# A change to a kernel

A Trainium2 kernel in raw Bass. Each change is traced through the code before it is run; then its result is given, and at the end why.

## The inputs

The reference program's inputs, by name, type and shape:

~~~text
x: float32 [6250, 256]
src: int32 [206250]
dst: int32 [206250]
L0_gnn_W0: float32 [256, 256]
L0_gnn_b0: float32 [256]
L0_gnn_g0: float32 [256]
L0_gnn_bt0: float32 [256]
L0_gnn_W1: float32 [256, 256]
L0_gnn_b1: float32 [256]
L0_gnn_g1: float32 [256]
L0_gnn_bt1: float32 [256]
L0_ffn_gate_w: float32 [256, 16]
L0_ffn_gate_b: float32 [16]
L0_ffn_w1: float32 [16, 256, 512]
L0_ffn_b1: float32 [16, 512]
L0_ffn_w2: float32 [16, 512, 256]
L0_ffn_b2: float32 [16, 256]
L0_ffn_gamma: float32 [256]
L0_ffn_beta: float32 [256]
~~~

## The kernel

This version passes the check below. Parts that the changes do not touch are left out, as marked.

~~~python
from contextlib import ExitStack, contextmanager
import numpy as np
import concourse.bass as bass
from concourse import mybir
F32 = mybir.dt.float32
F32R = mybir.dt.float32r
BF16 = mybir.dt.bfloat16
FP16 = mybir.dt.float16
I32 = mybir.dt.int32
U32 = mybir.dt.uint32
U8 = mybir.dt.uint8
ALU = mybir.AluOpType
ACT = mybir.ActivationFunctionType
AX = mybir.AxisListType
P = 128
N = 6250
D = 256
NT = -(-N // P)
NPAD = NT * P
LAST = N - (NT - 1) * P
E = 206250
ROWS = -(-E // (P * P))
# ... lines 23 to 25 left out
BD = 2
SLOTS = P
REAL = SLOTS - BD
WIN = 8
BW = WIN // BD
WSLOTS = 3 * P
WT = 7
NBLK = WT * P * BW
KEYS = NT * BD
# ... lines 35 to 38 left out
NE = 16
FF = 512
# ... lines 41 to 44 left out
class Chain:
    def __init__(self, engine, sem):
        self.engine, self.sem, self.n = engine, sem, 0
    def __call__(self, ins):
        self.later(ins)
        self.engine.wait_ge(self.sem, self.n)
# ... lines 51 to 56 stand in the diff
            return ctx.enter_context(nc.sbuf_tensor(name, shape, dt))
        def ps(name, shape):
            return ctx.enter_context(nc.psum_tensor(name, shape, F32))
# ... lines 60 to 67 stand in the diff
        row_i = sb("row_i", [P, WT, P], I32)
        cnt = sb("cnt", [P, WT], F32)
        win_start, win_start_i = sb("win_start", [P, WT], F32), sb("win_start_i", [P, WT], I32)
        win_i = sb("win_i", [P, WT, WSLOTS], I32)
        sub = sb("sub", [P, WT, BW], F32)
        start_i = sb("start_i", [P, WT, BW], I32)
# ... lines 74 to 100 stand in the diff
                sp.dma_start(m.codes.rearrange("(p c) -> p c", p=P), dst_i[:]).then_inc(s_codes, 16)
                sp.wait_ge(s_deg, 1)
                sp.dma_start(m.deg.rearrange("(w p d) -> p w d", p=P, d=WIN), deg[:]).then_inc(s_degd, 16)
# ... lines 104 to 113 stand in the diff
                    act.activation(lo[:, w % 2, :, :], lo_i[:, w, :, :], ACT.Copy).then_inc(s_lo, 1)
                    if w >= 1:
                        act.wait_ge(s_lo_t, w)
                        act.activation(block_columns(m.loT, w - 1), lt[(w - 1) % 2][:].rearrange("p (j b) -> p j b", j=BW), ACT.Copy).then_inc(s_ev2, 1)
                act.wait_ge(s_lo_t, WT)
                act.activation(block_columns(m.loT, WT - 1), lt[(WT - 1) % 2][:].rearrange("p (j b) -> p j b", j=BW), ACT.Copy).then_inc(s_ev2, 1)
# ... lines 120 to 130 stand in the diff
                for w in range(WT):
                    pool.iota(code[:, w, :, REAL:SLOTS], pattern=[[loop * BD, BW], [loop, BD]], base=loop * P * WIN * w,
                              channel_multiplier=loop * WIN).then_inc(s_const, 1)
                rows = m.codes.rearrange("(r c) -> r c", c=P)
                edges = m.codes.rearrange("(e o) -> e o", o=1)
                pool.wait_ge(s_codes, 16)
                pool.wait_ge(s_row, 1)
# ... lines 138 to 144 left out
                for w in range(WT):
                    pool.wait_ge(s_start, w + 1)
                    for j in range(BW):
                        pool.indirect_dma_start(out=code[:, w, j, 0:REAL], out_offset=None, in_=edges,
                                                in_offset=bass.IndirectOffsetOnAxis(ap=start_i[:, w, j:j + 1], axis=0)).then_inc(s_slots[w], 16)
            @block.vector
# ... lines 151 to 170 stand in the diff
                step(dve.tensor_scalar(row_i[:], row_i[:], CODE, None, ALU.arith_shift_right))
                for w in range(WT):
                    step(dve.tensor_scalar(below[:, 0:P], row_i[:, w, :], first[:, w, 0:1], 0.0, ALU.is_lt, ALU.add,
                                           accum_out=cnt[:, w:w + 1]))
                step(dve.scalar_tensor_tensor(out=win_start[:], in0=rowf[:], scalar=float(P), in1=cnt[:], op0=ALU.mult, op1=ALU.add))
                dve.tensor_copy(win_start_i[:], win_start[:]).then_inc(s_win, 1)
                step(dve.memset(sub[:], 0.0))
                for w in range(WT):
# ... lines 179 to 186 stand in the diff
                    dve.wait_ge(s_key_t, w + 1)
                    dve.tensor_scalar(block_columns(m.keyT, w), pt[w % 2][:].rearrange("p (j b) -> p j b", j=BW), 500.0, None,
                                      ALU.min).then_inc(s_ev, 1)
                for w in range(WT):
                    q = w % 2
                    dve.wait_ge(s_slots[w], 16 * BW)
# ... lines 193 to 211 stand in the diff
                                       accum_out=sums[:, 1:2]))
# ... lines 213 to 230 stand in the diff
                    if w >= 2:
                        pe.wait_ge(s_ev2, w - 1)
                    for j in range(BW):
                        last = pe.transpose(lt[w % 2][:, j * P:(j + 1) * P], lo[:, w % 2, j, :], m.ident[:])
                    last.then_inc(s_lo_t, 1)
                    pe.wait_ge(s_keys, w + 1)
                    if w >= 2:
                        pe.wait_ge(s_ev, w - 1)
                    for j in range(BW):
# ... lines 240 to 246 stand in the diff
    def __init__(self, nc):
        self.nc, self.live = nc, []
    def __call__(self, name):
# ... lines 250 to 255 left out
def wait(engine, sem, value):
    if not isinstance(value, int) or value > 0:
        engine.wait_ge(sem, value)
def for_tiles(engine, body, total, unroll, first=None):
    first = unroll if first is None else first
# ... lines 261 to 269 left out
def dis_stage(nc, m):
    with ExitStack() as ctx:
        deg = ctx.enter_context(nc.sbuf_tensor("deg_rows", [NT, P], F32))
        root = ctx.enter_context(nc.sbuf_tensor("deg_root", [NT, P], F32))
        pt = ctx.enter_context(nc.psum_tensor("dis_ps", [P, NT], F32))
# ... lines 275 to 278 left out
            def _(sp):
                sp.dma_start(deg[:], m.deg[0:NPAD].rearrange("(t p) -> t p", p=P)).then_inc(s_in, 16)
            @block.scalar
            def _(act):
                act.wait_ge(s_in, 16)
                act.activation(root[:], deg[:], ACT.Sqrt).then_inc(s_root, 1)
            @block.vector
            def _(dve):
                dve.wait_ge(s_root, 1)
                dve.reciprocal(deg[:], root[:]).then_inc(s_inv, 1)
                dve.wait_ge(s_t, 1)
                dve.tensor_copy(m.dis[:], pt[:]).then_inc(s_done, 1)
            @block.tensor
            def _(pe):
                pe.wait_ge(s_inv, 1)
                pe.transpose(pt[:], deg[:], m.ident[0:NT, 0:NT]).then_inc(s_t, 1)
def project_pe(pe, t, r, m, s, w):
    pe.wait_ge(s.lhs, t + 1)
    wait(pe, s.hf, t - 1)
    for k in range(2):
        last = pe.matmul(s.hp_ps[r % 2][:, 0:D], s.lhs_t[r % 2][:, k, :], w[:, k, :], start=(k == 0), stop=(k == 1))
# ... lines 300 to 311 left out
def project_buffers(ctx, nc, m, tag):
    def sem(name):
        return m.sem(f"{name}{tag}")
    s = Names()
    s.lhs_t = [ctx.enter_context(nc.sbuf_tensor(f"lhs{tag}{i}", [P, 2, P], F32)) for i in range(2)]
# ... lines 317 to 325 left out
    RING = 4
    with ExitStack() as ctx:
        sem = m.sem
        def sb(name, shape, n):
            return [ctx.enter_context(nc.sbuf_tensor(f"{name}{i}", shape, F32)) for i in range(n)]
# ... lines 331 to 336 left out
        s_w, s_st, s_mv, s_root, s_rstd, s_xn, s_tr, s_zero, s_seen = (sem(n) for n in (
            "w0_in", "ln0_stats_ready", "ln0_mv_ready", "ln0_root_ready", "ln0_rstd_ready", "xn_ready", "xt_ready", "x_tail_zeroed", "ln0_stats_seen"))
# ... lines 339 to 422 left out
    def sem(name):
        return m.sem(f"{name}{tag}")
# ... lines 425 to 430 left out
    s.bias = bias
# ... lines 432 to 452 left out
        last = pe.transpose(s.zt_ps[r][:, c * P:(c + 1) * P], s.z_t[r][:, c * P:(c + 1) * P], m.ident[:])
# ... lines 454 to 467 left out
    at = t * size if isinstance(t, int) else engine.snap(engine.to_reg(t * size), min_val=0, max_val=store.shape[0] - size)
# ... lines 469 to 471 left out
    return value if isinstance(value, int) else engine.snap(engine.to_reg(value), min_val=0, max_val=1 << 20)
def tail_store(sp, t, r, m, s):
    at = tile_at(sp, m.zT, t, D, F32)
# ... lines 475 to 480 left out
    RING = 2
# ... lines 482 to 485 left out
        sem = m.sem
# ... lines 487 to 603 left out
            def _(pool):
                pool.memset(zero[:], 0.0).then_inc(s_zero, 1)
                pool.wait_ge(s_zero, 1)
                for g in range(MT // ROUND):
                    pool.dma_start(m.rows[g * ROUND * P:(g + 1) * ROUND * P, :].rearrange("(p n) d -> p n d", p=P),
                                   zero[:].unsqueeze(1).to_broadcast([P, ROUND, D])).then_inc(s_zeroed, 16)
                pool.wait_ge(s_zeroed, 16 * (MT // ROUND))
# ... lines 611 to 616 left out
    RING = 4
    with ExitStack() as ctx:
        def sb(name, shape, dt):
            return ctx.enter_context(nc.sbuf_tensor(name, shape, dt))
# ... lines 621 to 630 left out
            def _(sp):
                with when(sp, m, BAD):
                    sp.dma_start(code[:], m.codes.rearrange("(p c) -> p c", p=P)).then_inc(s_in, 16)
# ... lines 634 to 650 left out
            def _(pe):
                with when(pe, m, BAD):
                    def count(t, r, u):
                        pe.wait_ge(s_one, t + 1)
                        pe.matmul(total[:], lo1[r][:], hi1[r][:], start=isinstance(t, int) and t == 0,
                                  stop=isinstance(t, int) and t == CH - 1).then_inc(s_used, 1)
                    for_slots(pe, count, CH, RING)
            @block.scalar
            def _(act):
                with when(act, m, BAD):
                    act.wait_ge(s_used, CH)
                    act.activation(root[:], total[:], ACT.Sqrt, bias=m.ones[:, 0:1]).then_inc(s_root, 1)
def any_sums(nc, m, tag, bias):
    RING = 4
    with ExitStack() as ctx:
        def sb(name, shape, n, dt=F32):
            return [ctx.enter_context(nc.sbuf_tensor(f"{name}{tag}{i}", shape, dt)) for i in range(n)]
        def sem(name):
            return m.sem(f"{name}{tag}")
# ... lines 670 to 673 left out
        diag, equal = sb("any_diag", [P, P], 2), sb("any_equal", [P, P], 2)
        h_rows, sums, new = sb("any_h_rows", [P, D], RING), sb("any_sums", [P, D], RING), sb("any_new", [P, D], RING)
# ... lines 676 to 678 left out
        s_edges, s_split, s_row, s_now, s_diag, s_dst, s_equal, s_part, s_new, s_seen, s_seen2 = (sem(n) for n in (
            "any_edges_in", "any_edges_split", "any_row_ready", "any_now_ready", "any_diag_ready", "any_dst_rows_ready", "any_equal_ready",
            "any_part_ready", "any_new_ready", "any_rows_may_load", "any_sums_may_load"))
        s_stored = [sem(f"any_row_stored{i}_") for i in range(2)]
        s_h, s_old, s_sent = ([sem(f"{n}{i}_") for i in range(RING)] for n in ("any_h_rows_in", "any_sums_in", "any_sums_stored"))
# ... lines 684 to 761 left out
            def _(act):
                with when(act, m, BAD):
                    for_slots(act, lambda t, r, u: tail_relu(act, t, r, u, m, s), NT, 2)
# ... lines 765 to 790 left out
        s_mv, s_root, s_dve = (m.sem(n + tag) for n in ("bn_mv_ready", "bn_root_ready", "bn_step"))
# ... lines 792 to 804 left out
            def _(act):
                act.wait_ge(s_mv, 1)
                act.activation(root[:], mv[:, :, 1], ACT.Sqrt, bias=m.eps[:, 0:1]).then_inc(s_root, 1)
def load_zt(sp, t, r, u, m, zt, s_in, s_free, free):
    at = tile_at(sp, m.zT, t, D, F32)
# ... lines 810 to 812 left out
    RING = 4
# ... lines 814 to 818 left out
        s_w, s_half = m.sem("w1_in"), m.sem("lhs_half_ready")
        with nc.Block() as block:
            @block.sync
            def _(sp):
                sp.dma_start(w[:], w_dram.rearrange("(k p) n -> p k n", p=P)).then_inc(s_w, 16)
                for_slots(sp, lambda t, r, u: load_zt(sp, t, r, u, m, zt, s_in, s.h, t - RING + 1), NT, RING)
# ... lines 825 to 836 left out
            def _(pe):
                pe.wait_ge(s_w, 16)
                def tile(t, r, u):
                    pe.wait_ge(s_half, t + 1)
                    project_pe(pe, t, r, m, s, w)
                for_slots(pe, tile, NT, RING)
# ... lines 843 to 871 left out
        sem = m.sem
# ... lines 873 to 902 left out
                    def step(t, r, u, prod, tail):
                        if not isinstance(t, int) or t + 2 < NT:
                            load(t + 2, r)
                        if tail:
                            tail_store(sp, t - 1, 1 - r, m, s)
# ... lines 908 to 914 left out
                    def step(t, r, u, prod, tail):
                        if tail:
                            tail_add(dve, t - 1, 1 - r, m, s)
                        if not isinstance(t, int) or t + 1 < NT:
                            widen(dve, t + 1, 1 - r, u + r, 0, SPLIT, s_v)
                        if tail:
                            tail_stats(dve, t - 1, 1 - r, m, s, LAST if isinstance(t, int) and t - 1 == NT - 1 else P)
# ... lines 922 to 926 left out
                    def step(t, r, u, prod, tail):
                        if tail:
                            tail_low(act, t - 1, 1 - r, m, s)
                        if not isinstance(t, int) or t + 1 < NT:
                            widen(act, t + 1, 1 - r, u + r, SPLIT, NT, s_a)
                        if tail:
                            tail_relu(act, t - 1, 1 - r, u + (r - 1), m, s)
# ... lines 934 to 953 left out
def gate_stage(nc, m, x, gate_w, gate_b, beta, ew1):
    RING = 4
    with ExitStack() as ctx:
        sem = m.sem
        def sb(name, shape, dt=F32):
            return ctx.enter_context(nc.sbuf_tensor(name, shape, dt))
# ... lines 960 to 981 left out
        (s_w, s_zero, s_zn, s_zb, s_x1, s_st, s_seen, s_mv, s_root, s_rstd, s_xn, s_xt, s_xc, s_g, s_lg) = (sem(n) for n in (
            "gate_w_in", "x_gate_tail_zeroed", "zn_ready", "z_back", "x1_ready", "ln1_stats_ready", "ln1_stats_seen", "ln1_mv_ready",
            "ln1_root_ready", "ln1_rstd_ready", "xn1_ready", "xn1_transposed", "xn1_t_copied", "gate_ready", "logit_ready"))
# ... lines 985 to 994 left out
        with nc.Block() as block:
# ... lines 996 to 1009 left out
                def step(t, r, u):
                    if has(t, -3):
                        load(t + 3, (r + 3) % 4, u)
                    if has(t, 2):
                        at = tile_at(sp, m.x1b, t - 2, D, F32)
                        sp.wait_ge(s_x1b, t - 1)
                        sp.dma_start(at, x1b[r % 2][:]).then_inc(s_x1o[r % 2], 16)
# ... lines 1017 to 1024 left out
                def step(t, r, u):
                    if has(t, 1):
                        q = (r + 1) % 2
                        pool.wait_ge(s_x1, t)
                        wait(pool, s_x1o[q], 16 * (2 * u + (r - 1) // 2))
                        pool.sem_inc(s_seen2, 1)
                        pool.tensor_tensor(x1b[q][:], x1[(r + 3) % RING][:], bet[:], ALU.add).then_inc(s_x1b, 1)
# ... lines 1032 to 1059 left out
            def _(pe):
# ... lines 1061 to 1068 left out
                def step(t, r, u):
# ... lines 1070 to 1077 left out
                    if has(t, 4):
# ... lines 1079 to 1081 left out
                        for c in range(2):
                            last = pe.matmul(gps[q][:, 0:NE], xnT[q][:, c, :], gw[:, c, :], start=(c == 0), stop=(c == 1))
# ... lines 1084 to 1118 left out
def at_tile(t, lag):
    return slice(t + lag, t + lag + 1) if isinstance(t, int) else bass.ds(t + lag, 1)
def route_stage(nc, m):
    TE = NT * NE
    HALF = TE // 2
    with ExitStack() as ctx:
        sem = m.sem
        def sb(name, shape, dt=F32):
            return ctx.enter_context(nc.sbuf_tensor(name, shape, dt))
        rank_i, rank = sb("rank_i", [P, NE], I32), sb("rank", [P, NE])
        tile_i, tile_f = sb("tile_i", [1, MT], I32), sb("tile_f", [1, MT])
        below, all_ones = sb("below_diag", [P, P], BF16), sb("all_ones", [P, P], BF16)
        valid = sb("valid", [P, NT])
        rest, score = sb("rest", [P, NT, NE]), sb("score", [P, NT, NE])
        one = [sb(f"one{i}", [P, NT, NE]) for i in range(2)]
        both, place = sb("both", [P, NT, NE], BF16), sb("place", [P, NT, NE])
# ... lines 1135 to 1138 left out
        end = [sb(f"end{i}", [P, NE]) for i in range(2)]
# ... lines 1140 to 1144 left out
        tot = ctx.enter_context(nc.psum_tensor("total_ps", [P, 2, 512], F32))
        s_pool, s_ready, s_dve, s_oh, s_mm, s_diff, s_e = (sem(n) for n in (
            "route_pool_step", "route_constants", "route_step", "one_hots_ready", "ranks_ready", "gap_ready", "exp_ready"))
        with nc.Block() as block:
            @block.gpsimd
            def _(pool):
                step = Chain(pool, s_pool)
                pool.iota(rank_i[:], pattern=[[-1, NE]], base=NE, channel_multiplier=0).then_inc(s_ready, 1)
                pool.iota(tile_i[:], pattern=[[1, MT]], base=0, channel_multiplier=0).then_inc(s_ready, 1)
                step(pool.memset(below[:], 1.0))
                pool.memset(all_ones[:], 1.0).then_inc(s_ready, 1)
                pool.affine_select(out=below[:], in_=below[:], compare_op=ALU.is_gt, fill=0.0, base=0,
                                   pattern=[[1, P]], channel_multiplier=-1).then_inc(s_ready, 1)
# ... lines 1158 to 1163 stand in the diff
                wide = [P, NT, NE]
                dve.wait_ge(s_ready, 5)
                step(dve.tensor_copy(rank[:], rank_i[:]))
                step(dve.tensor_copy(tile_f[:], tile_i[:]))
# ... lines 1168 to 1222 left out
            def _(act):
                act.wait_ge(s_diff, 1)
                act.activation(m.weight[1][:], m.weight[1][:], ACT.Exp).then_inc(s_e, 1)
            @block.tensor
            def _(pe):
                pe.wait_ge(s_oh, 1)
                for c in range(2):
                    part = both[:].rearrange("p t e -> p (t e)")[:, c * HALF:(c + 1) * HALF]
                    pe.matmul(pre[:, c, 0:HALF], below[:], part, start=True, stop=True)
                    last = pe.matmul(tot[:, c, 0:HALF], all_ones[:], part, start=True, stop=True)
                last.then_inc(s_mm, 1)
def scatter_stage(nc, m, eb1, ew2, eb2):
    RING = 4
    with ExitStack() as ctx:
# ... lines 1237 to 1263 stand in the diff
                    wait(act, s_sent[r], 32 * u)
                    act.activation(xn[r][:].unsqueeze(1), m.xn[:, at_tile(t, 0), :], ACT.Copy).then_inc(s_in, 1)
                for k in range(4):
                    act.dma_start(m.ew2[:, k, :, :], ew2[:, k * P:(k + 1) * P, :].rearrange("e p f -> p e f")).then_inc(s_w, 16)
                for_slots(act, copy, NT, RING)
                act.wait_ge(m.s_weights, 32)
# ... lines 1270 to 1295 stand in the diff
                    pool.wait_ge(s_at, 2 * (t + 1))
                    pool.sem_inc(s_seen, 1)
                    for k in range(2):
                        pool.indirect_dma_start(out=m.rows, out_offset=bass.IndirectOffsetOnAxis(ap=at[k][r][0:n, :], axis=0),
                                                in_=xn[r][0:n, :], in_offset=None).then_inc(s_sent[r], 16)
                for_slots(pool, send, NT, RING)
                for r in range(RING):
                    pool.wait_ge(s_sent[r], 32 * ((NT + RING - 1 - r) // RING))
def expert_stage(nc, m):
    RING = 2
    with ExitStack() as ctx:
        sem = m.sem
        def sb(name, shape, n, dt=F32):
            return [ctx.enter_context(nc.sbuf_tensor(f"{name}{i}", shape, dt)) for i in range(n)]
        def ps(name):
            return [ctx.enter_context(nc.psum_tensor(f"{name}{i}", [P, 512], F32)) for i in range(2)]
# ... lines 1312 to 1319 stand in the diff
            rounds = (MT - 8) // 4
            with engine.Fori(0, rounds) as i:
                for k in range(4):
# ... lines 1323 to 1327 left out
        with nc.Block() as block:
            @block.sync
            def _(sp):
                rows, ys = m.rows.rearrange("n d -> (n d)").bitcast(U8), m.ys.rearrange("n d -> (n d)").bitcast(U8)
                def load(t, r):
                    at = tile_at(sp, rows, t, D, F32)
# ... lines 1334 to 1337 left out
                def step(t, r, u):
                    if has(t, -2):
                        load(t + 2, (r + 2) % 4)
                    if has(t, 3):
                        q = (r + 1) % 4
                        at = tile_at(sp, ys, t - 3, D, F32)
                        sp.wait_ge(s_yc, t - 2)
                        sp.dma_start(at, ye[q][:]).then_inc(s_out[q], 16)
# ... lines 1346 to 1349 left out
            def _(pe):
                def step(t, r, u):
                    if has(t, 0):
                        pe.wait_ge(s_in[r], 16 * (u + 1))
                        wait(pe, s_xc, t - 1)
                        for c in range(2):
# ... lines 1356 to 1362 stand in the diff
                        last.then_inc(s_ht, 1)
                    if has(t, 1):
# ... lines 1365 to 1375 stand in the diff
                        e = pe.value_load(m.expert[0:1, at_tile(t, -3)], min_val=0, max_val=NE - 1)
                        pe.wait_ge(s_hc, t - 2)
                        wait(pe, s_yc, t - 4)
                        pe.matmul(yps[q][:, 0:D], m.pick[:, bass.ds(e, 1), :].rearrange("k o n -> k (o n)"), m.eb2[:], start=True, stop=False)
                        for k in range(4):
                            last = pe.matmul(yps[q][:, 0:D], hT[q][:, k, :], m.ew2[:, k, bass.ds(e, 1), :].rearrange("p o f -> p (o f)"),
# ... lines 1382 to 1385 left out
            def _(act):
                def step(t, r, u):
                    if has(t, 0):
                        act.wait_ge(s_xt, t + 1)
                        wait(act, s_h, t - 1)
                        act.activation(xT[r % 2][:].rearrange("p c n -> p (c n)"), xps[r % 2][:, 0:D], ACT.Copy).then_inc(s_xc, 1)
                    if has(t, 1):
# ... lines 1393 to 1407 stand in the diff
                        wait(dve, s_out[q], 16 * (u if r == 3 else u - 1))
                        dve.tensor_copy(ye[q][:], yps[q % 2][:, 0:D]).then_inc(s_yc, 1)
                steps(dve, step)
def combine_stage(nc, m, gamma, out):
    RING = 4
    with ExitStack() as ctx:
        sem = m.sem
        def sb(name, shape, n, dt=F32):
            return [ctx.enter_context(nc.sbuf_tensor(f"{name}{i}", shape, dt)) for i in range(n)]
        gam = ctx.enter_context(nc.sbuf_tensor("gamma_sb", [P, D], F32))
        y1, y2, x1, res = (sb(n, [P, D], RING) for n in ("y1_", "y2_", "x1_beta_c", "res"))
        at = [sb(f"from{k}_", [P, 1], RING, I32) for k in range(2)]
# ... lines 1420 to 1423 left out
        s_at, s_seen, s_part, s_y, s_st, s_seen2, s_mv, s_root, s_rstd, s_scaled, s_res = (sem(n) for n in (
# ... lines 1425 to 1435 left out
        with nc.Block() as block:
# ... lines 1437 to 1463 left out
                def step(t, r, u):
                    if has(t, 0):
                        pool.wait_ge(s_at, 2 * (t + 1))
                        wait(pool, s_y, t - RING + 1)
                        pool.sem_inc(s_seen, 1)
                        for k, y in enumerate((y1, y2)):
                            pool.indirect_dma_start(out=y[r][:], out_offset=None, in_=m.ys,
                                                    in_offset=bass.IndirectOffsetOnAxis(ap=at[k][r][:], axis=0)).then_inc(s_got[r], 16)
# ... lines 1472 to 1513 left out
            def _(act):
                def index(t, r, u):
                    wait(act, s_got[r], 32 * u)
                    for k in range(2):
                        act.activation(at[k][r][:], m.slot[k][:, at_tile(t, 0)], ACT.Copy).then_inc(s_at, 1)
# ... lines 1519 to 1529 left out
def program(nc, x, src, dst, w0, b0, g0, bt0, w1, b1, g1, bt1, gate_w, gate_b, ew1, eb1, ew2, eb2, gamma, beta, out):
    def dram(name, shape, dt):
        return nc.dram_tensor(name, shape, dt).ap()
    m = Names()
    m.codes = dram("edge_codes", [EPAD], I32)
    m.deg = dram("degrees", [NBLK * BD], F32)
    m.counts = dram("counts", [NT * P * NT * P], U8)
    m.zT = dram("z_t", [NT * P * D * 4], U8)
    m.x1b = dram("x1_beta_dram", [NT * P * D * 4], U8)
    m.any_h = dram("any_h_dram", [(NT + 1) * P * D * 4], U8)
# ... lines 1540 to 1546 stand in the diff
    with ExitStack() as ctx:
        def sb(name, shape, dt):
            return ctx.enter_context(nc.sbuf_tensor(name, shape, dt))
        m.iota16, m.iota4 = sb("iota16", [P, P], FP16), sb("iota4", [P, P, 4], FP16)
        m.ident, m.ones = sb("ident", [P, P], F32), sb("ones", [P, P], F32)
        m.flags = sb("flags", [P, 2], I32)
# ... lines 1553 to 1556 left out
        m.scale, m.offset = sb("bn_scale", [P, 2], F32), sb("bn_offset", [P, 2], F32)
        with nc.sbuf_tensor("keyT", [P, NBLK], FP16) as m.keyT, nc.sbuf_tensor("loT", [P, NBLK], FP16) as m.loT:
# ... lines 1559 to 1562 left out
            with nc.sbuf_tensor("h", [P, NT, 2, D], F32R) as m.h:
# ... lines 1564 to 1575 left out
        m.slot = [sb(f"slot{k}", [P, NT], I32) for k in range(2)]
        m.expert = sb("tile_expert", [1, MT], I32)
        m.xn = sb("xn_kept", [P, NT, D], F32)
        with ExitStack() as big:
# ... lines 1580 to 1591 stand in the diff
        combine_stage(nc, m, gamma, out)
def parameter_stage(nc, m, columns):
    s_in, s_eps = m.sem("parameters_in"), m.sem("eps_set")
    with nc.Block() as block:
        @block.sync
        def _(sp):
            with nc.allow_non_contiguous_dma(reason="six vectors of 256 words"):
                for t, v in columns:
                    sp.dma_start(t[:], v.rearrange("(c p) -> p c", p=P)).then_inc(s_in, 16)
            sp.wait_ge(s_in, 16 * len(columns))
        @block.vector
        def _(dve):
            dve.memset(m.eps[:], EPS).then_inc(s_eps, 1)
# ... lines 1605 to 1618 left out
~~~

## The check

Each version is built for the chip and then run in the instruction-level simulator with its race detector on. The run must end, and the outputs must be finite and agree with the reference within bounds. A version can fail by a data race, a semaphore race, a deadlock, NaN or inf, wrong values, a read of memory that it has not written, or a refusal by the build. The simulator fills memory that was never written with NaN and refuses most reads of bytes that still belong to an earlier tile. The race detector takes semaphore waits and drains, with what follows from them, as order. Queue order serves between TensorE's matmuls and transposes, except in the row-tile case below; on another engine it does not order a compute instruction's write after an earlier compute instruction's read, whatever the distance. It also counts as data races, when nothing orders them, two engines on one PSUM bank and 32-partition quadrant, reads included; two matmuls from different row tiles of one tiling mode into one bank and quadrant; and two Pool instructions in which different Q7 cores both read or both write the same 16 partitions, the cores being counted from each operand's start partition. A wait on an engine's compute instruction covers its earlier compute instructions. Most reads of SBUF or PSUM bytes last written under another tensor's name are refused, padding included.

## Change 1, to the kernel above

~~~diff
--- before.py
+++ after.py
@@ -51,6 +51,8 @@
     def later(self, ins):
         self.n += 1
         ins.then_inc(self.sem, 1)
+    def settle(self):
+        self.engine.wait_ge(self.sem, self.n)
 def edge_stage(nc, m, src, dst):
     with ExitStack() as ctx:
         def sb(name, shape, dt):
@@ -60,8 +62,10 @@
         sem = m.sem
         iota_i = sb("iota_i", [P, P], I32)
         src_i, dst_i = sb("src_i", [P, CH], I32), sb("dst_i", [P, CH], I32)
-        head_i, head = sb("head_i", [P, ROWS], I32), sb("head", [P, ROWS], F32)
-        head_diag = sb("head_diag", [P, ROWS, P], F32)
+        head_i, head = sb("head_i", [P, ROWS], I32), sb("head", [P, ROWS], FP16)
+        ident16, ones16 = sb("ident16", [P, P], FP16), sb("ones16", [P, P], FP16)
+        head_diag, heads = sb("head_diag", [P, ROWS, P], FP16), sb("heads", [P, ROWS * P], FP16)
+        window_i, window = sb("window_i", [P, WT], I32), sb("window", [P, WT], F32)
         first_i, first = sb("first_i", [P, WT, BW], I32), sb("first", [P, WT, WIN // BD], F32)
         below = sb("below", [P, ROWS * P], BF16)
         rowf, rowi = sb("rowf", [P, WT], F32), sb("rowi", [P, WT], I32)
@@ -74,27 +78,29 @@
         code = sb("code", [P, WT, BW, SLOTS], I32)
         slot_dst, hi, lo_i = (sb(n, [P, WT, BW, SLOTS], I32) for n in ("slot_dst", "hi", "lo_i"))
         dl, no_dst, key, lo = (sb(n, [P, 2, BW, SLOTS], F32) for n in ("dl", "no_dst", "key", "lo"))
-        hit = sb("hit", [P, SLOTS], BF16)
+        hit = sb("hit", [P, 2, WIN, SLOTS], BF16)
+        minus = sb("minus_128", [P, 1], F32)
         deg = sb("deg", [P, WT, WIN], F32)
         over = sb("over", [P, WT * WIN], BF16)
         sums, bad = sb("sums", [P, 2], F32), sb("bad", [P, 1], F32)
         head_ps = ps("head_ps", [P, 4, 512])
         pt = [ps(f"keys_ps{i}", [P, 512]) for i in range(2)]
         lt = [ps(f"los_ps{i}", [P, 512]) for i in range(2)]
-        (s_pads, s_src_in, s_dst_in, s_code, s_codes, s_const, s_pool, s_dve, s_diag, s_heads, s_row, s_rows, s_win, s_start, s_lo_i, s_lo,
+        (s_pads, s_pads_src, s_src_in, s_dst_in, s_code, s_codes, s_const, s_pool, s_dve, s_diag, s_heads, s_row, s_rows, s_win, s_start, s_lo_i, s_lo,
          s_keys, s_key_t, s_lo_t, s_ev, s_ev2, s_deg, s_degd, s_sums, s_total) = (sem(n) for n in (
-             "pads_set", "src_in", "dst_in", "codes_packed", "codes_stored", "constants_ready", "pool_step", "dve_step",
+             "dst_pads_set", "src_pads_set", "src_in", "dst_in", "codes_packed", "codes_stored", "constants_ready", "pool_step", "dve_step",
              "head_diagonals_ready", "heads_ready", "row_index_ready", "rows_in", "window_starts_ready", "block_starts_ready",
              "los_ready", "los_widened", "keys_ready", "keys_transposed", "los_transposed", "keys_copied", "los_copied",
              "degrees_ready", "degrees_stored", "sums_ready", "total_ready"))
+        s_heads_copied, s_dl, s_no_dst = sem("heads_copied"), sem("dl_ready"), sem("no_dst_ready")
         s_window = [sem(f"window_in{w}") for w in range(WT)]
         s_slots = [sem(f"slots_in{w}") for w in range(WT)]
         full = E // CH
-        heads = head_ps[:].rearrange("p a b -> p (a b)")[:, 0:ROWS * P]
+        head_sums = head_ps[:].rearrange("p a b -> p (a b)")[:, 0:ROWS * P]
         with nc.Block() as block:
             @block.sync
             def _(sp):
-                sp.wait_ge(s_pads, 2)
+                sp.wait_ge(s_pads, 1)
                 sp.dma_start(dst_i[0:full, :], dst[0:full * CH].rearrange("(p c) -> p c", p=full)).then_inc(s_dst_in, 16)
                 sp.dma_start(dst_i[full:full + 1, 0:E - full * CH], dst[full * CH:E].rearrange("(a c) -> a c", a=1)).then_inc(s_dst_in, 16)
                 sp.wait_ge(s_code, 1)
@@ -104,10 +110,16 @@
                 sp.wait_ge(s_degd, 16)
             @block.scalar
             def _(act):
-                act.wait_ge(s_pads, 2)
+                act.wait_ge(s_pads_src, 1)
                 act.dma_start(src_i[0:full, :], src[0:full * CH].rearrange("(p c) -> p c", p=full)).then_inc(s_src_in, 16)
                 act.dma_start(src_i[full:full + 1, 0:E - full * CH], src[full * CH:E].rearrange("(a c) -> a c", a=1)).then_inc(s_src_in, 16)
+                act.wait_ge(s_heads, 1)
+                act.activation(heads[:], head_sums, ACT.Copy).then_inc(s_heads_copied, 1)
                 for w in range(WT):
+                    act.wait_ge(s_dl, w + 1)
+                    if w >= 2:
+                        act.wait_ge(s_keys, w - 1)
+                    act.activation(no_dst[:, w % 2, :, :], dl[:, w % 2, :, :], ACT.Relu, scale=128.0, bias=minus[:, 0:1]).then_inc(s_no_dst, 1)
                     act.wait_ge(s_lo_i, w + 1)
                     if w >= 2:
                         act.wait_ge(s_lo_t, w - 1)
@@ -120,11 +132,14 @@
             @block.gpsimd
             def _(pool):
                 step = Chain(pool, s_pool)
+                pool.memset(src_i[96:P, :], 0).then_inc(s_pads_src, 1)
+                pool.wait_ge(s_pads_src, 1)
                 step(pool.memset(m.ident[:], 0.0))
                 pool.affine_select(out=m.ident[:], in_=m.ident[:], compare_op=ALU.not_equal, fill=1.0, base=0,
                                    pattern=[[-1, P]], channel_multiplier=1).then_inc(s_const, 1)
                 pool.memset(m.ones[:], 1.0).then_inc(s_const, 1)
                 pool.iota(first_i[:], pattern=[[P * WIN, WT], [BD, BW]], base=0, channel_multiplier=WIN).then_inc(s_const, 1)
+                pool.iota(window_i[:], pattern=[[P, WT]], base=0, channel_multiplier=1).then_inc(s_const, 1)
                 step(pool.iota(iota_i[:], pattern=[[1, P]], base=0, channel_multiplier=0))
                 pool.tensor_copy(m.iota16[:], iota_i[:]).then_inc(s_const, 1)
                 loop = (1 << CODE) + 1
@@ -151,20 +166,24 @@
             def _(dve):
                 step = Chain(dve, s_dve)
                 dve.memset(dst_i[96:P, :], NO_NODE).then_inc(s_pads, 1)
-                dve.memset(src_i[96:P, :], 0).then_inc(s_pads, 1)
-                dve.wait_ge(s_const, 4 + WT)
+                step.later(dve.memset(minus[:], -128.0))
+                dve.wait_ge(s_const, 5 + WT)
                 step.later(dve.tensor_copy(first[:], first_i[:]))
                 step.later(dve.tensor_copy(m.iota4[:], m.iota16[:].unsqueeze(2).to_broadcast([P, P, 4])))
+                step.later(dve.tensor_copy(window[:], window_i[:]))
+                step.later(dve.tensor_copy(ident16[:], m.ident[:]))
+                step(dve.tensor_copy(ones16[:], m.ones[:]))
                 dve.wait_ge(s_dst_in, 32)
-                step(dve.tensor_copy(head[:], dst_i[:].rearrange("p (r c) -> p r c", c=P)[:, :, 0]))
-                dve.tensor_tensor(head_diag[:], m.ident[:].unsqueeze(1).to_broadcast([P, ROWS, P]),
+                step(dve.tensor_scalar(head_i[:], dst_i[:].rearrange("p (r c) -> p r c", c=P)[:, :, 0], 3, None, ALU.arith_shift_right))
+                step(dve.tensor_copy(head[:], head_i[:]))
+                dve.tensor_tensor(head_diag[:], ident16[:].unsqueeze(1).to_broadcast([P, ROWS, P]),
                                   head[:].unsqueeze(2).to_broadcast([P, ROWS, P]), ALU.mult).then_inc(s_diag, 1)
                 dve.wait_ge(s_src_in, 32)
                 dve.scalar_tensor_tensor(out=dst_i[:], in0=dst_i[:], scalar=CODE, in1=src_i[:], op0=ALU.logical_shift_left,
                                          op1=ALU.bitwise_or).then_inc(s_code, 1)
-                dve.wait_ge(s_heads, 1)
+                dve.wait_ge(s_heads_copied, 1)
                 for w in range(WT):
-                    step(dve.tensor_scalar(below[:], heads, first[:, w, 0:1], 0.0, ALU.is_lt, ALU.add, accum_out=rowf[:, w:w + 1]))
+                    step(dve.tensor_scalar(below[:], heads[:], window[:, w:w + 1], 0.0, ALU.is_lt, ALU.add, accum_out=rowf[:, w:w + 1]))
                 step(dve.tensor_scalar(rowf[:], rowf[:], -1.0, 0.0, ALU.add, ALU.max))
                 dve.tensor_copy(rowi[:], rowf[:]).then_inc(s_row, 1)
                 dve.wait_ge(s_rows, 16 * WT)
@@ -179,8 +198,9 @@
                     dve.wait_ge(s_window[w], 16)
                     step(dve.tensor_scalar(win_i[:, w, :], win_i[:, w, :], CODE, None, ALU.arith_shift_right))
                     for j in range(1, BW):
-                        step(dve.tensor_scalar(below[:, 0:WSLOTS], win_i[:, w, :], first[:, w, j:j + 1], 0.0, ALU.is_lt, ALU.add,
+                        step.later(dve.tensor_scalar(below[:, j * WSLOTS:(j + 1) * WSLOTS], win_i[:, w, :], first[:, w, j:j + 1], 0.0, ALU.is_lt, ALU.add,
                                                accum_out=sub[:, w, j:j + 1]))
+                    step.settle()
                     step(dve.tensor_scalar(sub[:, w, :], sub[:, w, :], win_start[:, w:w + 1], None, ALU.add))
                     dve.tensor_copy(start_i[:, w, :], sub[:, w, :]).then_inc(s_start, 1)
                 def copy_keys(w):
@@ -193,19 +213,24 @@
                     dve.tensor_scalar(lo_i[:, w, :, :], code[:, w, :, :], P - 1, None, ALU.bitwise_and).then_inc(s_lo_i, 1)
                     step.later(dve.tensor_scalar(hi[:, w, :, :], code[:, w, :, :], 7, (1 << CODE - 7) - 1, ALU.arith_shift_right, ALU.bitwise_and))
                     step(dve.tensor_scalar(slot_dst[:, w, :, :], code[:, w, :, :], CODE, None, ALU.arith_shift_right))
-                    step(dve.tensor_tensor(dl[:, q, :, :], slot_dst[:, w, :, :], first[:, w, :].unsqueeze(2).to_broadcast([P, BW, SLOTS]), ALU.subtract))
-                    step.later(dve.tensor_scalar(no_dst[:, q, :, :], dl[:, q, :, :], 1.0, 128.0, ALU.is_gt, ALU.mult))
+                    if w >= 2:
+                        dve.wait_ge(s_no_dst, w - 1)
+                    dve.tensor_tensor(dl[:, q, :, :], slot_dst[:, w, :, :], first[:, w, :].unsqueeze(2).to_broadcast([P, BW, SLOTS]),
+                                      ALU.subtract).then_inc(s_dl, 1)
+                    dve.wait_ge(s_dl, w + 1)
                     if w >= 2:
                         dve.wait_ge(s_key_t, w - 1)
                     step(dve.scalar_tensor_tensor(out=key[:, q, :, :], in0=hi[:, w, :, :], scalar=float(BD), in1=dl[:, q, :, :],
                                                   op0=ALU.mult, op1=ALU.add))
-                    dve.tensor_tensor(key[:, q, :, :], key[:, q, :, :], no_dst[:, q, :, :], ALU.add).then_inc(s_keys, 1)
                     for j in range(BW):
                         for d in range(BD):
-                            step(dve.tensor_scalar(hit[:], dl[:, q, j, :], float(d), 0.0, ALU.is_equal, ALU.add,
-                                                   accum_out=deg[:, w, j * BD + d:j * BD + d + 1]))
+                            step.later(dve.tensor_scalar(hit[:, q, j * BD + d, :], dl[:, q, j, :], float(d), 0.0, ALU.is_equal, ALU.add,
+                                                         accum_out=deg[:, w, j * BD + d:j * BD + d + 1]))
+                    dve.wait_ge(s_no_dst, w + 1)
+                    dve.tensor_tensor(key[:, q, :, :], key[:, q, :, :], no_dst[:, q, :, :], ALU.add).then_inc(s_keys, 1)
                     if w >= 1:
                         copy_keys(w - 1)
+                step.settle()
                 dve.sem_inc(s_deg, 1)
                 step(dve.reduce_sum(sums[:, 0:1], deg[:].rearrange("p w d -> p (w d)"), AX.X))
                 step(dve.tensor_scalar(over[:], deg[:].rearrange("p w d -> p (w d)"), 255.0, 0.0, ALU.is_gt, ALU.add,
@@ -213,18 +238,18 @@
                 dve.sem_inc(s_sums, 1)
                 copy_keys(WT - 1)
                 dve.wait_ge(s_total, 1)
-                step(dve.tensor_scalar(bad[:], heads[:, 0:1], float(E + NBLK * BD), None, ALU.not_equal))
-                step(dve.tensor_tensor(bad[:], bad[:], heads[:, 1:2], ALU.add))
+                step(dve.tensor_scalar(bad[:], head_sums[:, 0:1], float(E + NBLK * BD), None, ALU.not_equal))
+                step(dve.tensor_tensor(bad[:], bad[:], head_sums[:, 1:2], ALU.add))
                 step(dve.tensor_scalar(m.flags[:, BAD:BAD + 1], bad[:], 0.0, None, ALU.is_gt))
                 step(dve.tensor_scalar(m.flags[:, GOOD:GOOD + 1], bad[:], 0.0, None, ALU.is_equal))
             @block.tensor
             def _(pe):
-                pe.wait_ge(s_const, 4 + WT)
+                pe.wait_ge(s_const, 5 + WT)
                 pe.wait_ge(s_diag, 1)
                 diag = head_diag[:].rearrange("p r c -> p (r c)")
                 for a in range(0, ROWS * P, 512):
                     end = min(a + 512, ROWS * P)
-                    last = pe.matmul(heads[:, a:end], m.ones[:], diag[:, a:end], start=True, stop=True)
+                    last = pe.matmul(head_sums[:, a:end], ones16[:], diag[:, a:end], start=True, stop=True)
                 last.then_inc(s_heads, 1)
                 for w in range(WT):
                     pe.wait_ge(s_lo, w + 1)
@@ -240,7 +265,7 @@
                         last = pe.transpose(pt[w % 2][:, j * P:(j + 1) * P], key[:, w % 2, j, :], m.ident[:])
                     last.then_inc(s_key_t, 1)
                 pe.wait_ge(s_sums, 1)
-                pe.matmul(heads[:, 0:2], m.ones[:], sums[:], start=True, stop=True).then_inc(s_total, 1)
+                pe.matmul(head_sums[:, 0:2], m.ones[:], sums[:], start=True, stop=True).then_inc(s_total, 1)
 def block_columns(t, w):
     return t[:, w * P * BW:(w + 1) * P * BW].rearrange("p (b j) -> p j b", j=BW)
 class Semaphores:
@@ -1158,6 +1183,10 @@
                 step(pool.memset(valid[:], 1.0))
                 pool.affine_select(out=valid[:, NT - 1:NT], in_=valid[:, NT - 1:NT], compare_op=ALU.is_gt, fill=0.0, base=LAST,
                                    pattern=[[0, 1]], channel_multiplier=-1).then_inc(s_ready, 1)
+                step(pool.memset(m.pick[:], 0.0))
+                for k in range(3):
+                    step(pool.affine_select(out=m.pick[:], in_=m.pick[:], compare_op=ALU.not_equal, fill=1.0, base=-NE * k,
+                                            pattern=[[-1, NE], [0, P]], channel_multiplier=1))
             @block.vector
             def _(dve):
                 step = Chain(dve, s_dve)
@@ -1237,27 +1266,32 @@
         sem = m.sem
         xn = [ctx.enter_context(nc.sbuf_tensor(f"xn_s{i}", [P, D], F32)) for i in range(RING)]
         at = [[ctx.enter_context(nc.sbuf_tensor(f"at{k}_{i}", [P, 1], I32)) for i in range(RING)] for k in range(2)]
-        brow = ctx.enter_context(nc.sbuf_tensor("bias_rows", [P, 96], F32))
-        bres = ctx.enter_context(nc.sbuf_tensor("bias_rest", [P, 96], F32))
-        bpart = ctx.enter_context(nc.sbuf_tensor("bias_parts", [P, 3, 96], BF16))
-        s_w, s_b, s_pick, s_dve, s_parts, s_pst, s_pin = (sem(n) for n in (
-            "expert_weights2_in", "expert_bias_in", "pick_step", "bias_step", "bias_parts_ready", "bias_parts_stored", "bias_parts_in"))
+        rows1 = ctx.enter_context(nc.sbuf_tensor("bias1_rows", [NE * FF // P, P], F32))
+        brow = ctx.enter_context(nc.sbuf_tensor("bias2_rows", [P, NE * D // P], F32))
+        bres = ctx.enter_context(nc.sbuf_tensor("bias2_rest", [P, NE * D // P], F32))
+        bpart = ctx.enter_context(nc.sbuf_tensor("bias2_parts", [P, 3, NE * D // P], BF16))
+        columns = ctx.enter_context(nc.psum_tensor("bias1_ps", [P, NE * FF // P], F32))
+        s_w, s_b, s_b1, s_col, s_b1t, s_dve, s_parts, s_pst, s_pin = (sem(n) for n in (
+            "expert_weights2_in", "bias2_in", "bias1_in", "bias1_columns_ready", "bias1_copied", "bias_step", "bias_parts_ready",
+            "bias_parts_stored", "bias_parts_in"))
         s_in = sem("rows_copied")
         s_seen = sem("send_may_start")
         s_at, s_sent = sem("at_ready"), [sem(f"rows_sent{i}") for i in range(RING)]
         with nc.Block() as block:
             @block.sync
             def _(sp):
-                sp.dma_start(brow[:, 0:64], eb1.rearrange("e f -> (e f)").rearrange("(p n) -> p n", p=P)).then_inc(s_b, 16)
-                sp.dma_start(brow[:, 64:96], eb2.rearrange("e f -> (e f)").rearrange("(p n) -> p n", p=P)).then_inc(s_b, 16)
+                sp.dma_start(rows1[:], eb1.rearrange("e (c p) -> (e c) p", p=P)).then_inc(s_b1, 16)
+                sp.dma_start(brow[:], eb2.rearrange("e f -> (e f)").rearrange("(p n) -> p n", p=P)).then_inc(s_b, 16)
                 sp.wait_ge(s_parts, 1)
                 for k in range(3):
-                    sp.dma_start(m.b1_parts[k, :].rearrange("(p n) -> p n", p=P), bpart[:, k, 0:64]).then_inc(s_pst, 16)
-                    sp.dma_start(m.b2_parts[k, :].rearrange("(p n) -> p n", p=P), bpart[:, k, 64:96]).then_inc(s_pst, 16)
-                sp.wait_ge(s_pst, 96)
-                sp.dma_start(m.eb1[:], m.b1_parts.rearrange("k (e f) -> (k e) f", e=NE)).then_inc(s_pin, 16)
+                    sp.dma_start(m.b2_parts[k, :].rearrange("(p n) -> p n", p=P), bpart[:, k, :]).then_inc(s_pst, 16)
+                sp.wait_ge(s_pst, 48)
                 sp.dma_start(m.eb2[:], m.b2_parts.rearrange("k (e f) -> (k e) f", e=NE)).then_inc(s_pin, 16)
-                sp.wait_ge(s_pin, 32)
+                sp.wait_ge(s_pin, 16)
+            @block.tensor
+            def _(pe):
+                pe.wait_ge(s_b1, 16)
+                pe.transpose(columns[:], rows1[:], m.ident[0:NE * FF // P, 0:NE * FF // P]).then_inc(s_col, 1)
             @block.scalar
             def _(act):
                 def copy(t, r, u):
@@ -1270,26 +1304,23 @@
                 act.wait_ge(s_w, 64)
             @block.vector
             def _(dve):
+                def index(t, r, u):
+                    wait(dve, s_sent[r], 32 * u)
+                    for k in range(2):
+                        dve.tensor_copy(at[k][r][:], m.slot[k][:, at_tile(t, 0)]).then_inc(s_at, 1)
+                for_slots(dve, index, NT, RING)
                 step = Chain(dve, s_dve)
-                dve.wait_ge(s_b, 32)
+                dve.wait_ge(s_col, 1)
+                dve.tensor_copy(m.b1t[:], columns[:]).then_inc(s_b1t, 1)
+                dve.wait_ge(s_b, 16)
                 step(dve.tensor_copy(bpart[:, 0, :], brow[:]))
                 step(dve.tensor_tensor(bres[:], brow[:], bpart[:, 0, :], ALU.subtract))
                 step(dve.tensor_copy(bpart[:, 1, :], bres[:]))
                 step(dve.tensor_tensor(brow[:], bres[:], bpart[:, 1, :], ALU.subtract))
                 step(dve.tensor_copy(bpart[:, 2, :], brow[:]))
                 dve.sem_inc(s_parts, 1)
-                def index(t, r, u):
-                    wait(dve, s_sent[r], 32 * u)
-                    for k in range(2):
-                        dve.tensor_copy(at[k][r][:], m.slot[k][:, at_tile(t, 0)]).then_inc(s_at, 1)
-                for_slots(dve, index, NT, RING)
             @block.gpsimd
             def _(pool):
-                step = Chain(pool, s_pick)
-                step(pool.memset(m.pick[:], 0.0))
-                for k in range(3):
-                    step(pool.affine_select(out=m.pick[:], in_=m.pick[:], compare_op=ALU.not_equal, fill=1.0, base=-NE * k,
-                                            pattern=[[-1, NE], [0, P]], channel_multiplier=1))
                 def send(t, r, u):
                     n = LAST if isinstance(t, int) and t == NT - 1 else P
                     pool.wait_ge(s_in, t + 1)
@@ -1312,8 +1343,8 @@
         xe, xT, hid, hT, ye = sb("xe", [P, D], 4), sb("xeT", [P, 2, P], 2), sb("hid", [P, FF], 2), sb("hidT", [P, 4, P], 2), sb("ye", [P, D], 4)
         xps, hps, tps, yps = ps("xe_ps"), ps("hid_ps"), ps("hidT_ps"), ps("ye_ps")
         s_in, s_out = [sem(f"xe_in{i}") for i in range(4)], [sem(f"ye_stored{i}") for i in range(4)]
-        s_xt, s_xc, s_h, s_relu, s_ht, s_hc, s_y, s_yc = (sem(n) for n in (
-            "xe_transposed", "xeT_copied", "hid_ready", "hid_relu", "hid_transposed", "hidT_copied", "ye_ready", "ye_copied"))
+        s_xt, s_xc, s_h, s_hid, s_ht, s_hc, s_y, s_yc = (sem(n) for n in (
+            "xe_transposed", "xeT_copied", "hid_ready", "hid_copied", "hid_transposed", "hidT_copied", "ye_ready", "ye_copied"))
         def steps(engine, body):
             for t in range(8):
                 body(t, t % 4, t // 4)
@@ -1356,7 +1387,7 @@
                             last = pe.transpose(xps[r % 2][:, c * P:(c + 1) * P], xe[r][:, c * P:(c + 1) * P], m.ident[:])
                         last.then_inc(s_xt, 1)
                     if has(t, 2):
-                        pe.wait_ge(s_relu, t - 1)
+                        pe.wait_ge(s_hid, t - 1)
                         wait(pe, s_hc, t - 3)
                         for c in range(4):
                             last = pe.transpose(tps[r % 2][:, c * P:(c + 1) * P], hid[r % 2][:, c * P:(c + 1) * P], m.ident[:])
@@ -1365,11 +1396,10 @@
                         q = (r + 1) % 2
                         e = pe.value_load(m.expert[0:1, at_tile(t, -1)], min_val=0, max_val=NE - 1)
                         pe.wait_ge(s_xc, t)
-                        wait(pe, s_relu, t - 2)
-                        pe.matmul(hps[q][:], m.pick[:, bass.ds(e, 1), :].rearrange("k o n -> k (o n)"), m.eb1[:], start=True, stop=False)
+                        wait(pe, s_hid, t - 2)
                         for k in range(2):
                             last = pe.matmul(hps[q][:], xT[q][:, k, :], m.ew1[:, k, bass.ds(e, 1), :].rearrange("p o f -> p (o f)"),
-                                             start=False, stop=(k == 1))
+                                             start=(k == 0), stop=(k == 1))
                         last.then_inc(s_h, 1)
                     if has(t, 3):
                         q = (r + 1) % 2
@@ -1393,15 +1423,19 @@
                         q = (r + 1) % 2
                         act.wait_ge(s_h, t)
                         wait(act, s_ht, t - 2)
-                        act.activation(hid[q][:], hps[q][:], ACT.Relu).then_inc(s_relu, 1)
+                        act.activation(hid[q][:], hps[q][:], ACT.Copy).then_inc(s_hid, 1)
                 steps(act, step)
             @block.vector
             def _(dve):
                 def step(t, r, u):
                     if has(t, 2):
+                        e = dve.value_load(m.expert[0:1, at_tile(t, -2)], min_val=0, max_val=NE - 1)
                         dve.wait_ge(s_ht, t - 1)
                         wait(dve, s_y, t - 3)
-                        dve.tensor_copy(hT[r % 2][:].rearrange("p c n -> p (c n)"), tps[r % 2][:]).then_inc(s_hc, 1)
+                        for c in range(4):
+                            last = dve.tensor_scalar(hT[r % 2][:, c, :], tps[r % 2][:, c * P:(c + 1) * P], m.b1t[:, bass.ds(e * 4 + c, 1)], 0.0,
+                                                     ALU.add, ALU.max)
+                        last.then_inc(s_hc, 1)
                     if has(t, 3):
                         q = (r + 1) % 4
                         dve.wait_ge(s_y, t - 2)
@@ -1540,7 +1574,6 @@
     m.any_sum = dram("any_sum_dram", [(NT + 1) * P * D * 4], U8)
     m.rows = dram("expert_rows", [MT * P, D], F32)
     m.ys = dram("expert_out", [MT * P, D], F32)
-    m.b1_parts = dram("b1_parts", [3, NE * FF], BF16)
     m.b2_parts = dram("b2_parts", [3, NE * D], BF16)
     m.sem = Semaphores(nc)
     m.s_weights = nc.alloc_semaphore("expert_weights_in")
@@ -1580,12 +1613,12 @@
             def big_sb(name, shape, dt):
                 return big.enter_context(nc.sbuf_tensor(name, shape, dt))
             m.ew1 = big_sb("ew1", [P, 2, NE, FF], F32)
+            m.pick = big_sb("pick", [3 * NE, NE, P], BF16)
             with nc.sbuf_tensor("logits", [P, NT, NE], F32) as m.logits:
                 gate_stage(nc, m, x, gate_w, gate_b, beta, ew1)
                 route_stage(nc, m)
             m.ew2 = big_sb("ew2", [P, 4, NE, D], F32)
-            m.eb1, m.eb2 = big_sb("eb1", [3 * NE, FF], BF16), big_sb("eb2", [3 * NE, D], BF16)
-            m.pick = big_sb("pick", [3 * NE, NE, P], BF16)
+            m.b1t, m.eb2 = big_sb("b1_columns", [P, NE * FF // P], F32), big_sb("eb2", [3 * NE, D], BF16)
             m.sem.renew()
             scatter_stage(nc, m, eb1, ew2, eb2)
             expert_stage(nc, m)
~~~

### Trace

1. Hunks in order.
 - `Chain.settle`: a bare wait at the current count.
 - `edge_stage` buffers: `head`, `head_diag`, `heads` in FP16; `ident16`, `ones16`, `window`, `minus`; `hit` becomes `[P, 2, WIN, SLOTS]`. Semaphores `s_pads_src`, `s_heads_copied`, `s_dl`, `s_no_dst`.
 - sp, act and pool: pad waits split; act copies the heads and computes `no_dst` by Relu; pool clears the `src_i` pads and makes `window_i`.
 - dve and pe: heads shifted by 3, `s_const` target 5+WT, unchained sub and hit counts, key add moved later.
 - `route_stage`: builds `m.pick`.
 - `scatter_stage`: `eb1` transposed into `m.b1t` through PSUM `columns`; dve order reversed.
 - `expert_stage`: bias and relu move from PE/ACT to DVE with a register-indexed scalar.
 - `program`: allocations move.

2. Pads. E=206250, ROWS=13. CH is in an unprinted line, but the 13 columns per 128 give 1664; then full=123 and row 123 holds 1578 words. Pool writes `src_i[96:P]`; act waits `s_pads_src` 1 before both DMAs, and dve reads after `s_src_in` 32. The memset starts at partition 96, so counted from its start core 0 writes 96-111, while core 6 writes those in the following `memset(m.ident[:])`. Is that a Pool race? `pool.wait_ge(s_pads_src, 1)` lies between the two, and the Trainium skill asks for exactly such a semaphore wait between Pool instructions.

3. `s_const`. Pool increments: ident select, ones, `first_i`, `window_i`, `iota16` = 5, then 7 code iotas, 12 = 5+WT. All precede `pool.wait_ge(s_codes, 16)`, so no cycle arises with the dve and pe waits.

4. Heads. The old test was head < 8k with k = 128w+p; the new one is head>>3 < k, equivalent on integers. Real heads reach 781, exact in FP16. Could a pad head become infinite and give NaN against a zero of `ident16`? NO_NODE is not printed; it must survive a left shift by CODE in int32, and CODE has to hold a 13-bit source, so NO_NODE>>3 stays within about 2^15, below 65504. Rounding there leaves it far above window 895.
   `ident16` is written by `later`, and `step(... ones16 ...)` waits past it. PE reads `ones16` after `s_diag`, an increment later in dve. Both matmul operands are FP16 and PSUM is fp32.

5. PSUM `head_ps`. PE writes 13*128=1664 columns over 4 banks; act waits `s_heads`, copies, and dve waits `s_heads_copied`. The late `head_sums[:, 0:2]` matmul waits `s_sums`, which dve raises after that wait, so act's read is ordered before it. Banks: 4+2+2 = 8, unchanged.

6. Sub counts. j=1..3 write `below` columns 384 to 1536, inside 1664, and separate `sub` columns. `step.settle()` precedes the add that reads `sub` and the next window's rewriting of `below`.

7. `no_dst` values. Relu(128*dl-128): dl=0 or 1 gives 0, dl=2 gives 128, larger gives more. The old code added 128 for every dl>1. Do bigger values alter keys? Real keys reach at most 97; spoiled ones are at least 130 and `min 500.0` caps them, so they still match nothing. A negative dl adds 0 in both forms. `minus` is written on dve long before the `s_dl` increment act waits for, and intervening chain waits cover it.

8. `dl`/`no_dst`/`key` rings. w=0: dve writes dl[0], `s_dl`=1; act writes no_dst[0], `s_no_dst`=1; dve forms key, 8 hits, waits `s_no_dst` 1, adds, `s_keys`=1. w=2: dve's `step(slot_dst)` covers the w=0 hit reads, and `s_no_dst` ≥1 covers act's read of dl[0]; act waits `s_keys` ≥1 before overwriting no_dst[0]; key[0] waits `s_key_t` ≥1. w=6 follows the same counts with 5 and 7. The key step waits before the add reads key. Each hit has its own slice, and its `deg` columns differ.

9. Deadlock at w=3? dve needs `s_no_dst` 4. Act needs `s_dl` 4, `s_keys` 2, and its trip 2 finished, which needs `s_lo_t` 2. PE trip 1's lo transposes need `s_lo` 2 and PE trip 0's `s_keys` 1; all are produced earlier. `copy_keys(2)` needs `s_key_t` 3: PE trip 2 needs `s_lo` 3, `s_ev2` 1, `s_keys` 3, `s_ev` 1, all already raised. The last trip has the same shape. After the loop, `step.settle()` precedes `dve.sem_inc(s_deg, 1)`, so `deg` is complete before sp stores it.

10. Space in `edge_stage`: growth is hit 3840 B, ident16/ones16 512 B, heads 3328 B offset by head_diag's halving; under 5 KiB, beside visible buffers of roughly half the partition. `m.pick` adds 16*128*2=4096 B during gate and route; that total cannot be formed from printed lines.

11. `m.pick`. Allocated in `big` before `logits`, so the `with` nesting stays last-in-first-out. The memset and three selects are each chained by `step`; it is read later under the same name by the `eb2` matmul. Nothing in `s_ready` counts changes.

12. Scatter. `rows1` is [64,128], row e*4+c; `columns` [128,64]; identity 64x64. PE waits `s_b1` 16, dve waits `s_col` 1. Nobody waits `s_b1t`: does that leave `m.b1t` loose? The later dve `step` waits cover earlier dve instructions, and its reader is also dve. brow is 32 wide, three stores give 48, one load 16. The reordered index loop waits only `s_sent`, which pool raises from `s_in` and `s_at`; none depend on the biases, so no cycle.

13. Expert. PE trip t transposes hid of tile t-2 into tps[r%2]; dve waits `s_ht` t-1 and loads expert t-2, matching. `m.b1t[:, e*4+c]` on partition p is eb1[e, c*128+p], as `hT[:, c, :]` needs. add then max 0 is the relu. `last.then_inc(s_hc, 1)` keeps one count per tile and covers three earlier writes; PE's `s_hc` t-2 and t-3 and dve's `s_y` t-3 still guard hT and tps. Without the bias matmul, `start=(k == 0)` opens the group. Act's `s_hid` replaces `s_relu` one for one.

14. Is the register-indexed pointer scalar legal? It is [P,1] fp32 in SBUF, index at most 63 of 64, with one PSUM tensor input. The Trainium skill allows a [P,1] operand but does not say whether its address may come from a register. No printed line refuses it, and `value_load` is already used on PE.

15. No ordering or value fault remains. The riskiest new access is act writing `no_dst[:, w % 2]` between dve's uses; `act.wait_ge(s_keys, w - 1)` closes it. Residual doubt rests with the dynamic scalar of step 14 and unseen space. The forecast is a pass.

Verdict before the run: it passes the check (chance of passing: 80 in 100).

### Result

The version passed the check.

## Why change 1 passed

A near version failed with a data race:

~~~text
RaceCondition: Serialization hazard (Pool instruction with Q7 core 0 writing SBUF partitions 96-111 then Pool instruction with Q7 core 6 writing SBUF partitions 96-111): the earlier instruction is Pool instruction #5 and engine Pool is only synchronized with Pool instructions through #4 when the current instruction issues; two Q7 cores both reading, or both writing, the same 16 SBUF partitions at the same time can corrupt data and hang the Pool engine (seen on trn2 hardware). Make the Pool engine wait for the earlier instruction's completion before it issues the current one.
Earlier instruction:
[cut]
~~~

From that version to this one:

~~~diff
--- before.py
+++ after.py
@@ -52,4 +52,6 @@
         self.n += 1
         ins.then_inc(self.sem, 1)
+    def settle(self):
+        self.engine.wait_ge(self.sem, self.n)
 def edge_stage(nc, m, src, dst):
     with ExitStack() as ctx:
@@ -132,4 +134,5 @@
                 step = Chain(pool, s_pool)
                 pool.memset(src_i[96:P, :], 0).then_inc(s_pads_src, 1)
+                pool.wait_ge(s_pads_src, 1)
                 step(pool.memset(m.ident[:], 0.0))
                 pool.affine_select(out=m.ident[:], in_=m.ident[:], compare_op=ALU.not_equal, fill=1.0, base=0,
@@ -198,5 +201,5 @@
                         step.later(dve.tensor_scalar(below[:, j * WSLOTS:(j + 1) * WSLOTS], win_i[:, w, :], first[:, w, j:j + 1], 0.0, ALU.is_lt, ALU.add,
                                                accum_out=sub[:, w, j:j + 1]))
-                    dve.wait_ge(s_dve, step.n)
+                    step.settle()
                     step(dve.tensor_scalar(sub[:, w, :], sub[:, w, :], win_start[:, w:w + 1], None, ALU.add))
                     dve.tensor_copy(start_i[:, w, :], sub[:, w, :]).then_inc(s_start, 1)
@@ -228,4 +231,5 @@
                     if w >= 1:
                         copy_keys(w - 1)
+                step.settle()
                 dve.sem_inc(s_deg, 1)
                 step(dve.reduce_sum(sums[:, 0:1], deg[:].rearrange("p w d -> p (w d)"), AX.X))
~~~

The place most easily broken is the Pool engine's new first instruction. `pool.memset(src_i[96:P, :], 0)` starts at partition 96, so with cores counted from the operand's start, core 0 writes 96-111. The next one, `pool.memset(m.ident[:], 0.0)`, starts at partition 0, so core 6 writes 96-111. `pool.wait_ge(s_pads_src, 1)` between them makes Pool wait for the first memset to complete.

The near version lacks that wait. Its message names core 0, then core 6, both writing partitions 96-111, with Pool synchronized only through #4 when #5 is the earlier instruction. The printed message does not name the operands, but these two memsets are the pair: the added wait is the only Pool line that differs, it stands between them, and the `step` around the second already covers both for every later Pool instruction. The rule comes from the check and the message; the Trainium skill likewise says consecutive Pool instructions are no barrier between Q7 cores. Before the change dve cleared these pads, and no printed Pool operand there started at 96.

The near version also lacked `step.settle()` before `dve.sem_inc(s_deg, 1)`. There the last window's hit counts, issued through `step.later`, would likely be unordered with the readers of `deg` (not run separately). The replacement inside the window loop only renames the same wait.

The trace in hindsight. The forecast was right. Step 2 decided it: it derived cores 0 and 6 on partitions 96-111 and closed the hazard with `pool.wait_ge(s_pads_src, 1)`, the line the near version lacked. Step 9 closed the other added wait, `step.settle()` before `s_deg`. Step 2 overstates the Trainium skill, which asks for the wait where a Pool instruction reads what another core wrote; the rule for two writes comes from the check. Recounted: 123 full rows with 1578 words left, 5+7 constants, 8 PSUM banks, `below` columns 384 to 1536 of 1664, keys up to 97 against 130, and 48 for the stores. Step 4's bound on NO_NODE and CODE and step 10's space totals rested on left-out lines. The pass settles, for the build and simulator, step 14's register-indexed scalar and the space doubt; the chip remains not run.

To carry over. When a change moves a write of a partial partition range onto Pool, count the Q7 cores from that operand's start partition and look for a completion wait before a neighbouring Pool instruction writes the same 16 partitions with another core. When chained steps become unwaited ones, check for a wait before the signal that publishes their results.
